# A change to a kernel

A Trainium2 kernel in raw Bass. Each change is traced through the code before it is run; then its result is given, and at the end why.

## The inputs

From the reference program:

~~~python
kernel_name = 'mk_adj_preln_d1_adj_r2_b2a7dd'
_drawn_inputs = setup_inputs
def setup_inputs(seed: int=0):
    np.random.seed(seed)
    _w = jnp.asarray
    def _rec_inputs():
        import jax
        import jax.numpy as jnp
        _gk = jax.random.key(seed)
        x = 7.22e-05 + 1 * jax.random.normal(jax.random.fold_in(_gk, 1), (4096, 512), jnp.float32)
        _a = jax.random.bernoulli(jax.random.fold_in(_gk, 2), 0.00195312, (4096, 4096))
        _a = jnp.logical_or(_a, jnp.swapaxes(_a, -1, -2))
        _a = jnp.logical_or(_a, jnp.eye(4096, dtype=bool))
        _af = _a.astype(jnp.float32)
        adj = _af
        return (x, adj)
    x, adj = _rec_inputs()
    def _L0_gnn_setup():
        import jax, jax.numpy as jnp
        import numpy as np
        N = 4096
        D = 512
        key = jax.random.key(seed)
        ks = jax.random.split(key, 13)
        w_scale = 1.0 / np.sqrt(D)
        inp = {'query': jax.random.normal(ks[0], (N, D), dtype=jnp.float32), 'key': jax.random.normal(ks[1], (N, D), dtype=jnp.float32), 'value': jax.random.normal(ks[2], (N, D), dtype=jnp.float32), 'adj_matrix': jax.random.randint(ks[3], (N, N), 0, 2).astype(jnp.float32), 'Wq': jax.random.normal(ks[4], (D, D), dtype=jnp.float32) * w_scale, 'bq': jax.random.normal(ks[5], (D,), dtype=jnp.float32) * 0.01, 'Wk': jax.random.normal(ks[6], (D, D), dtype=jnp.float32) * w_scale, 'bk': jax.random.normal(ks[7], (D,), dtype=jnp.float32) * 0.01, 'Wv': jax.random.normal(ks[8], (D, D), dtype=jnp.float32) * w_scale, 'bv': jax.random.normal(ks[9], (D,), dtype=jnp.float32) * 0.01, 'Wm': jax.random.normal(ks[10], (D, D), dtype=jnp.float32) * w_scale, 'bm': jax.random.normal(ks[11], (D,), dtype=jnp.float32) * 0.01}
        return inp
    _L0_gnn_all = _L0_gnn_setup()
    _L0_gnn_in = {k: v for k, v in _L0_gnn_all.items() if k in ('key', 'value', 'Wq', 'bq', 'Wk', 'bk', 'Wv', 'bv', 'Wm', 'bm')}
    del _L0_gnn_all
    return {'x': x, 'adj': adj, 'L0_gnn_key': _L0_gnn_in['key'], 'L0_gnn_value': _L0_gnn_in['value'], 'L0_gnn_Wq': _L0_gnn_in['Wq'], 'L0_gnn_bq': _L0_gnn_in['bq'], 'L0_gnn_Wk': _L0_gnn_in['Wk'], 'L0_gnn_bk': _L0_gnn_in['bk'], 'L0_gnn_Wv': _L0_gnn_in['Wv'], 'L0_gnn_bv': _L0_gnn_in['bv'], 'L0_gnn_Wm': _L0_gnn_in['Wm'], 'L0_gnn_bm': _L0_gnn_in['bm']}
def setup_inputs(seed=0):
    import zlib
    import numpy as np
    out = dict(_drawn_inputs(seed))
    spreads = {}
    factors = {'L0_gnn_bq': 64.0, 'L0_gnn_bk': 64.0, 'L0_gnn_bv': 6.089, 'L0_gnn_bm': 5.69}
    for name, (base, spread) in spreads.items():
        noise = np.random.default_rng([zlib.crc32(name.encode()), seed]).standard_normal(out[name].shape)
        drawn = base * np.exp(spread * noise) if base else spread * noise
        out[name] = jnp.asarray(drawn.astype(out[name].dtype))
    for name, factor in factors.items():
        out[name] = (out[name] * factor).astype(out[name].dtype)
    return out
~~~

## The kernel

This version passes the check below. Parts that the changes do not touch are left out, as marked.

~~~python
import concourse.bass as bass
from concourse import mybir
from contextlib import ExitStack
def adjacency_attention(nc, x, adj, key, value, Wq, bq, Wk, bk, Wv, bv, Wm, bm, out):
    fp32 = mybir.dt.float32
    fp16 = mybir.dt.float16
    bf16 = mybir.dt.bfloat16
    i32 = mybir.dt.int32
    ALU = mybir.AluOpType
    ACT = mybir.ActivationFunctionType
    X = mybir.AxisListType.X
    P = 128
# ... lines 13 to 18 left out
    PAIRS = 4
    BLK = 2 * PAIRS
    SB = N // (BLK * P)
    UNITS = SB * G * PAIRS
    SPAN = G * PAIRS
# ... lines 24 to 35 left out
    assert ROOT == 64.0 and ND == 4 and G == 4 and VC == 8 and N == SB * BLK * P
# ... lines 37 to 42 left out
    with ctx:
# ... lines 44 to 50 left out
        qT = sb("qT", [P, PAIRS, OPS, 2, 2, P], fp16)
        qrow = sb("qrow", [P, BLK, D])
        Oacc = sb("Oacc", [P, BLK, D])
# ... lines 54 to 77 left out
        kq = sb("kq", [P, 2])
        ounit = sb("ounit", [P, 1])
        cst = sb("cst", [P, 1])
        mhalf, half = sb("mhalf", [P, 1]), sb("half", [P, 1])
        hscale, eps = sb("hscale", [P, 1]), sb("eps", [P, 1])
        bn = sb("bn", [P, 2, 6])
        mv = sb("mv", [P, 2, 2])
        rstd = sb("rstd", [P, 2, 3])
        cvec = sb("cvec", [P, BLK, 3])
        qst = sb("qst", [P, BLK, 5])
        unit = sb("unit", [P, 2 * BLK])
        per = sb("per", [P, 2 * BLK])
        rs = sb("rs", [P, 2 * BLK, 3])
        mrun, nb = sb("mrun", [P, BLK, G]), sb("nb", [P, BLK, G])
        ps, corr = sb("ps", [P, BLK, G]), sb("corr", [P, BLK, G])
        lsum = sb("lsum", [P, BLK, G])
        rcp = sb("rcp", [P, 2, 2])
        kd = nc.dram_tensor("k_pieces", (G, OPS, P, 4 * CW), fp16, kind="Internal").ap()
        vd = nc.dram_tensor("v_chunks", (G * VC, P, 2 * D), fp16, kind="Internal").ap()
        def bank(name):
            return ctx.enter_context(nc.psum_tensor(name, [P, 512], fp32))
        Sb, Sc, Se = bank("Sb"), bank("Sc"), bank("Se")
        O = [bank("O0"), bank("O1")]
        Mb = [bank("M0"), bank("M1")]
        XB = bank("XB")
        BANK_OF = {1: Sb, 6: Sb, 7: Sb, 2: Sc, 4: Sc, 5: Se, 3: Se}
        A_BANKS = [Sb, Sc, Se, O[0]]
        ones = vin[0:1, 0, 0:P]
        oflat = Oacc[:, :, :].rearrange("p b d -> p (b d)")
        Wq_sb = oflat[:, 0:2048].rearrange("p (k d) -> p k d", k=ND)
        Wk_sb = oflat[:, 2048:4096].rearrange("p (k d) -> p k d", k=ND)
        vflat = Vb[:, :, :, :].rearrange("p v h d -> p (v h d)").bitcast(fp32)
        Wm_sb = vflat[:, 0:2048].rearrange("p (k d) -> p k d", k=ND)
        Wv_sb = vflat[:, 2048:4096].rearrange("p (k d) -> p k d", k=ND)
        WmT = pT[:, :, :, :, :].rearrange("p s h m n -> p (s h m n)").bitcast(fp32).rearrange("p (k d) -> p k d", k=ND)
        reps = ph[:, :, :, :, :].rearrange("p s t h d -> p (s t h d)").bitcast(fp32)
        def rep(i):
            return reps[:, i * ND * P:(i + 1) * ND * P].rearrange("p (k n) -> p k n", k=ND)
        bqrep, bkrep, bvrep = rep(0), rep(1), rep(2)
        kflat = Kb[:, :, :, :, :, :].rearrange("p o s h c n -> p (o s h c n)").bitcast(fp32)
        qflat = qrow[:, :, :].rearrange("p b d -> p (b d)")
        qTflat = qT[:, :, :, :, :, :].rearrange("p r o h c n -> p (r o h c n)").bitcast(fp32)
        zt = [Zb[:, t, :, :].rearrange("p i n -> p (i n)") for t in range(2)]
        K_TILE = [zt[0], zt[1], qflat[:, 0:2048], qflat[:, 2048:4096],
                  kflat[:, 0:2048], kflat[:, 2048:4096], kflat[:, 4096:6144], qTflat[:, 0:2048]]
        V_ORDER = [2, 3, 4, 5, 6, 7, 0, 1]
        v_slots = [oflat[:, 0:2048], oflat[:, 2048:4096], pT[:, :, :, :, :].rearrange("p s h m n -> p (s h m n)").bitcast(fp32)]
        V_TILE = [v_slots[s] for s in (0, 1, 2, 0, 1, 0, 1, 0)]
        V_AFTER = [None, None, None, 0, 1, 3, 4, 5]
        V_BY_ACT, V_BY_DVE = [2, 0, 4, 6, 7], [1, 3, 5]
        K0C = oflat.rearrange("p (t s d) -> p t s d", t=4, s=4)
        KT_BANKS = [O[0], O[1], XB]
        a_scrap = drop[:, :].bitcast(bf16)
        d_scrap = kin[:, :, :].rearrange("p t d -> p (t d)").bitcast(bf16)
        vout = xr[:, :].bitcast(fp16).rearrange("p (h d) -> p h d", h=2)
        JOBS = [("Q", 0), ("Q", 1)]
        EARLY, END = {}, {}
        def add_job(where, it, job):
            where[it] = len(JOBS)
            JOBS.append(job)
        add_job(END, 0, ("Q", 2))
        add_job(END, 1, ("Q", 3))
        for b in range(1, SB):
            for r in range(PAIRS):
                add_job(EARLY, SPAN * (b - 1) + 13 + r, ("Q", b * PAIRS + r))
        JOB_AT = {job: n for n, job in enumerate(JOBS)}
        def job_rows(n):
            kk = (2 * JOBS[n][1]) % BLK
            return qrow[:, kk, :], qrow[:, kk + 1, :]
        KJOBS = [(g, t) for g in range(1, G) for t in range(4)]
        NK = len(KJOBS)
        KJ_AT = {2: [0, 1], 3: [2, 3]}
        for m in range(4, NK):
            KJ_AT[m] = [m]
        ROUNDS = [(0, 2), (2, 4), (4, 6), (6, 7)]
        NR = len(ROUNDS)
        AT_ONE = {1: [(0, 0)], 2: [(0, 1)], 4: [(0, 2)], 5: [(0, 3)]}
        AT_TWO = {0: [(0, 0)], 1: [(0, 1)], 2: [(0, 2)], 3: [(0, 3), (1, 0)], 4: [(1, 1)], 5: [(1, 2)], 6: [(1, 3)]}
        def rounds_at(it, at):
            jobs = KJ_AT.get(it, [])
# ... lines 158 to 167 stand in the diff
            return kin[:, :, :]
        kstage = qh[:, :, :, :].rearrange("p o h d -> p (o h d)").rearrange("p (o h c n) -> p o h c n", o=OPS, h=2, c=2)
        FIRST_IN, FIRST_THROUGH = 6, 4
        IN_AT = {0: [6, 7]}
        THROUGH_AT = {0: [4, 5], 1: [6, 7]}
        for b in range(1, SB):
            for k in range(BLK):
                IN_AT[SPAN * (b - 1) + 4 + k] = [b * BLK + k]
                THROUGH_AT[SPAN * (b - 1) + 5 + k] = [b * BLK + k]
        def out_block(n, i):
            if 0 <= n < UNITS and (n // PAIRS) % G == G - 1:
                return n // SPAN * BLK + 2 * (n % PAIRS) + i
            return None
        LAST = UNITS + 4
        AUX = [("prep", k) for k in range(FIRST_THROUGH)]
        for it in range(LAST):
            if out_block(it - 3, 0) is not None:
                AUX.append(("out", out_block(it - 3, 0)))
            AUX += [("prep", k) for k in THROUGH_AT.get(it, [])]
            if out_block(it - 3, 1) is not None:
                AUX.append(("out", out_block(it - 3, 1)))
        A_PREP = {k: a for a, (w, k) in enumerate(AUX) if w == "prep"}
        A_OUT = {k: a for a, (w, k) in enumerate(AUX) if w == "out"}
        V_CONV = {it: [VC + 2 * (it - 2), VC + 1 + 2 * (it - 2)] for it in range(2, 14)}
        w_in = [sem(f"w_in{k}") for k in range(ND)]
        m_in, wv_in, bm_in, b_in = sem("m_in"), sem("wv_in"), sem("bm_in"), sem("b_in")
        kt_in = [sem(f"kt_in{g}") for g in range(8)]
        vt_in = [sem(f"vt_in{g}") for g in range(8)]
        x_in = [sem(f"x_in{s}") for s in range(2)]
        x2_in = sem("x2_in")
        stored = [sem(f"stored{s}") for s in range(2)]
        adj_in = [sem(f"adj_in{i}") for i in range(2)]
        pT_in = [sem(f"pT_in{k}") for k in range(4)]
        k_in = [sem(f"k_in{o}") for o in range(OPS)]
        kd_out = [sem(f"kd_out{o}") for o in range(OPS)]
        v_in = [sem(f"v_in{s}") for s in range(VS)]
        vd0_out, vd_out = sem("vd0_out"), sem("vd_out")
        vin_in = [sem(f"vin_in{k}") for k in range(2)]
        kin_in = [sem(f"kin_in{k}") for k in range(3)]
        kc, kx_mm, kx_hi, kx_lo, kj_out = sem("kc"), sem("kx_mm"), sem("kx_hi"), sem("kx_lo"), sem("kj_out")
        ho_in = sem("ho_in")
        j_out = [sem(f"j_out{h}") for h in range(2)]
        kt_mm, kt_hi, kt_lo, comb0 = sem("kt_mm"), sem("kt_hi"), sem("kt_lo"), sem("comb0")
        ident_ready, reps_ready = sem("ident_ready"), sem("reps_ready")
        start_mm, start_hi, start_act, start_dve = sem("start_mm"), sem("start_hi"), sem("start_act"), sem("start_dve")
        w_rows = sem("w_rows")
        ksq_a, ksq_d, vsq_a, vsq_d = sem("ksq_a"), sem("ksq_d"), sem("vsq_a"), sem("vsq_d")
        part_max, gm_flat, gm_max, gm_root, gm_all = (sem("part_max"), sem("gm_flat"), sem("gm_max"),
                                                      sem("gm_root"), sem("gm_all"))
        a_small, b_small, k_small, v_small = sem("a_small"), sem("b_small"), sem("k_small"), sem("v_small")
        ounit_ready, gmw = sem("ounit_ready"), sem("gmw")
        v0_hi, v0_lo, v_hi, v_lo = sem("v0_hi"), sem("v0_lo"), sem("v_hi"), sem("v_lo")
        bn_ready, stats_ready, rstd_step, rstd_ready = sem("bn_ready"), sem("stats_ready"), sem("rstd_step"), sem("rstd_ready")
        relu_seen = sem("relu_seen")
        xn_ready, row_hi, h_lo, o_lo, dotted = sem("xn_ready"), sem("row_hi"), sem("h_lo"), sem("o_lo"), sem("dotted")
        proj, m_free = sem("proj"), sem("m_free")
        q_max, q_chain, u_chain, q_scaled = sem("q_max"), sem("q_chain"), sem("u_chain"), sem("q_scaled")
        comb, j_hi, j_lo_p = sem("comb"), sem("j_hi"), sem("j_lo_p")
        prod, pv = sem("prod"), sem("pv")
        snap, cadd, masked, absd, dropd, maxd, nbd = (sem("snap"), sem("cadd"), sem("masked"), sem("absd"),
                                                      sem("dropd"), sem("maxd"), sem("nbd"))
        expd, p_hi, p_lo, lsumd, oacc, rcpd, xr_ready, res = (sem("expd"), sem("p_hi"), sem("p_lo"), sem("lsumd"),
                                                              sem("oacc"), sem("rcpd"), sem("xr_ready"), sem("res"))
        def wait(eng, s, v):
            if v > 0:
                eng.wait_ge(s, v)
        def prod_n(n, p):
            return OPS * n + ORDER.index(p) + 1
        def v_turn(q):
            return sum(1 for k in range(VC, q + 1) if k % VS == q % VS)
        def is_unit(n):
            return 0 <= n < UNITS
        def group(n):
            return (n // PAIRS) % G
        def blk16(n, i):
            return (n // SPAN * BLK + 2 * (n % PAIRS) + i) % (2 * BLK)
        def blk8(n, i):
            return 2 * (n % PAIRS) + i
        block = ctx.enter_context(nc.Block())
        @block.sync
        def _(sp):
# ... lines 249 to 254 left out
            def prep_T(k):
                wait(sp, h_lo, k + 1)
                wait(sp, proj, A_PREP[k] - 1)
                row_T(A_PREP[k])
# ... lines 259 to 270 left out
            def job_send(n, h):
# ... lines 272 to 274 left out
                n0 = (job[1] // PAIRS - 1) * SPAN + 12 + job[1] % PAIRS
# ... lines 276 to 278 left out
                sp.dma_start_transpose(qT[:, job[1] % PAIRS, lo:hi, :, :, :].rearrange("p o h c n -> p (o h c) n"),
                                       qh[:, lo:hi, :, :].rearrange("p o h d -> p (o h d)")).then_inc(j_out[h], 16)
            def k_load(n, p):
                phase = n // PAIRS + 1
                if n % PAIRS != PAIRS - 1 or phase >= SB * G or not is_unit(n):
# ... lines 284 to 298 left out
            def v_load(q):
# ... lines 300 to 302 left out
                if old >= 0:
                    phase, j = old // VC, old % VC
                    wait(sp, pv, 16 * (PAIRS * phase + PAIRS - 1) + VC + j + 1)
# ... lines 306 to 313 left out
            def store(k):
                wait(sp, res, k + 1)
                wait(sp, stored[k % 2], 16 * (k // 2))
                sp.dma_start(out[k * P:(k + 1) * P, :], Oacc[:, k % BLK, :]).then_inc(stored[k % 2], 16)
# ... lines 318 to 353 left out
            for it in range(LAST):
                n, u, v = it, it - 1, it - 2
                p_T(it - 2, 1, 1)
                if it >= 2:
                    for k in IN_AT.get(it - 1, []):
# ... lines 359 to 379 left out
                if v % PAIRS == PAIRS - 1 and v >= 0:
                    v_load(VC * (v // PAIRS + 1))
                    v_load(VC * (v // PAIRS + 1) + 1)
# ... lines 383 to 394 left out
                for k in IN_AT.get(it + 1, []):
# ... lines 396 to 402 left out
                if v % PAIRS == PAIRS - 1 and v >= 0:
                    v_load(VC * (v // PAIRS + 1) + 2)
                    v_load(VC * (v // PAIRS + 1) + 3)
                p_T(u, 1, 0)
                if v % PAIRS == PAIRS - 1 and v >= 0:
                    for j in range(4, VC - 1):
                        v_load(VC * (v // PAIRS + 1) + j)
# ... lines 410 to 412 left out
                if v % PAIRS == PAIRS - 1 and v >= 0:
                    v_load(VC * (v // PAIRS + 1) + VC - 1)
# ... lines 415 to 422 left out
        def _(pool):
# ... lines 424 to 442 left out
            def h_low(k):
                wait(pool, row_hi, A_PREP[k] + 1)
                nc.gpsimd.tensor_tensor(row[:, 1, :], xq[:, k % 2, :], row[:, 0, :], ALU.subtract).then_inc(h_lo, 1)
            def combine(n):
# ... lines 447 to 451 left out
                if n >= PAIRS:
                    pool.wait_ge(kx_mm, NR * NK)
                nc.gpsimd.tensor_tensor(cs[:, 0, :], x1a, x1b, ALU.add).then_inc(comb, 1)
                nc.gpsimd.tensor_tensor(cs[:, 2, :], x0a, x1a, ALU.subtract).then_inc(comb, 1)
                wait(pool, comb, 4 * n + 1)
                nc.gpsimd.tensor_tensor(cs[:, 1, :], cs[:, 0, :], x0a, ALU.subtract).then_inc(comb, 1)
                wait(pool, comb, 4 * n + 3)
                nc.gpsimd.tensor_tensor(cs[:, 3, :], x0b, cs[:, 1, :], ALU.subtract).then_inc(comb, 1)
            def key_combine(m):
                x0, x1 = kin_of(m)[:, 0, :], kin_of(m)[:, 1, :]
                wait(pool, kx_mm, NR * m)
                pool.wait_ge(kin_in[m % 3], 16 * (m // 3 + 1))
                pool.wait_ge(j_lo_p, 3 * PAIRS)
                nc.gpsimd.tensor_tensor(cs[:, 0, :], x1[:, 0:HALF], x0[:, 0:HALF], ALU.subtract).then_inc(kc, 1)
                nc.gpsimd.tensor_tensor(cs[:, 2, :], x1[:, HALF:D], x1[:, 0:HALF], ALU.subtract).then_inc(kc, 1)
                wait(pool, kc, 4 * m + 1)
                nc.gpsimd.tensor_tensor(cs[:, 1, :], x1[:, HALF:D], cs[:, 0, :], ALU.subtract).then_inc(kc, 1)
                wait(pool, kc, 4 * m + 3)
                nc.gpsimd.tensor_tensor(cs[:, 3, :], x0[:, HALF:D], cs[:, 1, :], ALU.subtract).then_inc(kc, 1)
            def q_low(n):
                x0, x1 = job_rows(n)
                dst = qh
                wait(pool, j_hi, 3 * n + 1)
                nc.gpsimd.tensor_tensor(dst[:, 0:2, 1, :], x0.rearrange("p (o d) -> p o d", o=2), dst[:, 0:2, 0, :],
                                        ALU.subtract).then_inc(j_lo_p, 1)
                wait(pool, j_hi, 3 * n + 2)
                nc.gpsimd.tensor_tensor(dst[:, 2, 1, :], x1[:, HALF:D], dst[:, 2, 0, :], ALU.subtract).then_inc(j_lo_p, 1)
                wait(pool, j_hi, 3 * n + 3)
                nc.gpsimd.tensor_tensor(dst[:, 3:7, 1, :], cs[:, :, :], dst[:, 3:7, 0, :], ALU.subtract).then_inc(j_lo_p, 1)
            def mask(n, i):
                wait(pool, cadd, 4 * n + 2 + 2 * i)
                wait(pool, adj_in[i], 16 * (n + 1))
                nc.gpsimd.tensor_tensor(Zb[:, n % 2, i, :], Zb[:, n % 2, i, :], adjb[:, i, :], ALU.mult).then_inc(masked, 1)
            def add_bias(k):
                wait(pool, x2_in, 16 * (k + 1))
                nc.gpsimd.tensor_tensor(xr[:, :], xr[:, :], obias[:, :], ALU.add).then_inc(xr_ready, 1)
            def root_of(c, n):
                pool.wait_ge(gm_max, n)
                nc.gpsimd.tensor_tensor(gmax[0:1, c + 1:c + 2], gmax[0:1, c:c + 1], half[0:1, :], ALU.pow).then_inc(gm_root, 1)
            rstd_of(0)
            rstd_of(1)
            h_low(0)
            h_low(1)
            rstd_of(2)
            rstd_of(3)
            h_low(2)
            h_low(3)
            pool.wait_ge(kt_in[0], 16)
            pool.wait_ge(kt_in[1], 16)
            pool.wait_ge(start_mm, 6)
            k0, k1 = [z.rearrange("p (s d) -> p s d", s=4) for z in zt]
            nc.gpsimd.tensor_tensor(K0C[:, 0, :, :], k1[:, :, 0:HALF], k0[:, :, 0:HALF], ALU.subtract).then_inc(comb0, 1)
            pool.wait_ge(comb0, 1)
            nc.gpsimd.tensor_tensor(K0C[:, 1, :, :], k1[:, :, HALF:D], K0C[:, 0, :, :], ALU.subtract).then_inc(comb0, 1)
            root_of(4, 2)
            nc.gpsimd.tensor_tensor(K0C[:, 2, :, :], k1[:, :, HALF:D], k1[:, :, 0:HALF], ALU.subtract).then_inc(comb0, 1)
            pool.wait_ge(comb0, 2)
            nc.gpsimd.tensor_tensor(K0C[:, 3, :, :], k0[:, :, HALF:D], K0C[:, 1, :, :], ALU.subtract).then_inc(comb0, 1)
            combine(0)
            q_low(0)
            rstd_of(4)
            rstd_of(5)
            h_low(4)
            h_low(5)
            combine(1)
            q_low(1)
            for it in range(LAST):
                n, u = it, it - 1
                if is_unit(u):
                    mask(u, 1)
                if out_block(it - 3, 0) is not None:
                    add_bias(out_block(it - 3, 0))
                if it in EARLY:
                    combine(EARLY[it])
                if it > 0:
                    for k in IN_AT.get(it, []):
                        rstd_of(k)
                if is_unit(n):
                    mask(n, 0)
                if it == 0:
                    for k in IN_AT[0]:
                        rstd_of(k)
                if out_block(it - 3, 1) is not None:
# ... lines 535 to 540 stand in the diff
                    q_low(EARLY[it])
# ... lines 542 to 549 stand in the diff
        def _(pe):
            def split_product(ps_, lhs, rhs, start, stop, onto=False):
                nc.tensor.matmul(ps_, lhs[0], rhs[0], start=start, stop=False, skip_group_check=onto)
                nc.tensor.matmul(ps_, lhs[0], rhs[1], start=False, stop=False, skip_group_check=onto)
                return nc.tensor.matmul(ps_, lhs[1], rhs[0], start=False, stop=stop, skip_group_check=onto)
            def project(a, weights):
                wait(pe, ho_in, 16 * (a + 1))
                if a >= 2:
                    what, k = AUX[a - 2]
                    if what == "prep":
# ... lines 560 to 567 stand in the diff
                last.then_inc(proj, 1)
            def flat_max(c0, cols, n):
                pe.wait_ge(part_max, n)
                for c in range(cols):
                    last = nc.tensor.matmul(XB[0:1, c * P:(c + 1) * P], c0[:, c:c + 1], ident[:, :], start=True, stop=True)
                last.then_inc(gm_flat, 1)
            def spread_max(c, s, n):
                pe.wait_ge(s, n)
                nc.tensor.matmul(XB[:, 300:301], ones, gmax[0:1, c:c + 1], start=True, stop=True).then_inc(gm_all, 1)
            def a_chunk(k):
                pe.wait_ge(w_in[k], 32)
                for s in range(ND):
                    last = nc.tensor.matmul(A_BANKS[s][:, :], Wq_sb[:, k, s * P:(s + 1) * P], Wk_sb[:, k, :],
                                            start=(k == 0), stop=(k == ND - 1))
                    if k == ND - 1:
                        last.then_inc(start_mm, 1)
            a_chunk(0)
            a_chunk(1)
            for k in range(2, ND):
                pe.wait_ge(w_in[k], 32)
            pe.wait_ge(reps_ready, 1)
            for k in range(ND):
                nc.tensor.matmul(O[1][:, :], bkrep[:, k, :], Wq_sb[:, k, :], start=(k == 0), stop=(k == ND - 1))
            for k in range(ND):
                last = nc.tensor.matmul(Mb[1][:, 0:1], bkrep[:, k, :], bqc[:, k:k + 1], start=(k == 0), stop=(k == ND - 1))
            last.then_inc(start_mm, 1)
            a_chunk(2)
            pe.wait_ge(ident_ready, 2)
            flat_max(wmax[:, 0:2], 2, 1)
            spread_max(2, gm_max, 1)
            a_chunk(3)
            pe.wait_ge(a_small, 1)
            for k in range(ND):
                last = nc.tensor.matmul(XB[:, :], bqrep[:, k, :], Wk_sb[:, k, :], start=(k == 0), stop=(k == ND - 1))
            last.then_inc(start_mm, 1)
            pe.wait_ge(start_dve, ND)
            project(0, A_sb)
            pe.wait_ge(w_rows, 1)
            project(1, A_sb)
            project(2, A_sb)
            pe.wait_ge(w_rows, 2)
            flat_max(kst[:, 0:1], 1, 2)
            spread_max(5, gm_root, 1)
            project(3, A_sb)
            def key_transposes(at):
                o = K_OP[ORDER[at]]
                rows = zt[1 if o == 2 else 0].rearrange("p (s d) -> p s d", s=4)
                left = HALF if o in (1, 2) else 0
                if o >= 3:
                    pe.wait_ge(comb0, {3: 1, 4: 2, 5: 3, 6: 4}[o])
                for c in range(2):
                    m = 2 * at + c
                    wait(pe, kt_lo, m - 2)
                    if m == 0:
                        pe.wait_ge(start_dve, ND)
                    if m == 1:
                        pe.wait_ge(w_rows, 1)
                    if m == 2:
                        pe.wait_ge(k_small, 1)
                    for s in range(4):
                        src = rows[:, s, left + c * P:left + (c + 1) * P] if o < 3 else K0C[:, o - 3, s, c * P:(c + 1) * P]
                        last = nc.tensor.transpose(KT_BANKS[m % 3][:, s * P:(s + 1) * P], src, ident[:, :])
                    last.then_inc(kt_mm, 1)
            wmv = Wm_sb.rearrange("f s (e k) -> f s k e", k=ND)
            def weight_transposes():
                pe.wait_ge(m_in, 16)
                pe.wait_ge(kt_lo, 2 * OPS)
                for k in range(ND):
                    if k >= 2:
                        pe.wait_ge(start_act, k - 1)
                    for s in range(ND):
                        last = nc.tensor.transpose(O[k % 2][:, s * P:(s + 1) * P], wmv[:, s, k, :], ident[:, :])
                    last.then_inc(start_mm, 1)
            def b_product(s):
                if s == 0:
                    pe.wait_ge(wv_in, 16)
                if s < 2:
                    pe.wait_ge(start_act, ND)
                else:
                    pe.wait_ge(start_dve, ND + s - 1)
                for k in range(ND):
                    last = nc.tensor.matmul(O[s % 2][:, :], Wv_sb[:, k, s * P:(s + 1) * P], WmT[:, k, :],
                                            start=(k == 0), stop=(k == ND - 1))
                last.then_inc(start_mm, 1)
            def out_bias():
                pe.wait_ge(b_small, 1)
                for k in range(ND):
                    last = nc.tensor.matmul(XB[:, :], bvrep[:, k, :], WmT[:, k, :], start=(k == 0), stop=(k == ND - 1))
                last.then_inc(start_mm, 1)
            def key_round(m, k):
                rows = kin_of(m)
                bank = kx_bank(m, k)
                pe.wait_ge(kin_in[m % 3], 16 * (m // 3 + 1))
                wait(pe, kx_lo, kx_before(m, k) + 1)
# ... lines 662 to 667 stand in the diff
                for o in range(o0, o1):
                    for c in range(2):
                        if o < 3:
                            left = (HALF if o > 0 else 0) + c * P
                            src = rows[:, 1 if o == 2 else 0, left:left + P]
                        else:
                            src = cs[:, o - 3, c * P:(c + 1) * P]
                        at = (2 * (o - o0) + c) * P
                        last = nc.tensor.transpose(bank[:, at:at + P], src, ident[:, :])
                last.then_inc(kx_mm, 1)
            def product(n, p):
                o, phase = K_OP[p], n // PAIRS
                if n % PAIRS == 0:
                    if phase == 0:
                        pe.wait_ge(kt_lo, 2 * (ORDER.index(p) + 1))
                    else:
                        pe.wait_ge(k_in[o], 16 * phase)
                if group(n) == 0:
                    j = JOB_AT[("Q", n // SPAN * PAIRS + n % PAIRS)]
                    pe.wait_ge(j_out[0 if Q_OP[p] < 3 else 1], 16 * (j + 1))
                if p == 1:
                    wait(pe, cadd, 4 * (n - 1) + 3)
                    wait(pe, snap, 4 * (n - 1) + 4)
                elif p == 2:
                    wait(pe, cadd, 4 * n)
                elif p == 5:
                    wait(pe, cadd, 4 * (n - 1) + 2)
                elif p == 6:
                    pe.wait_ge(snap, 4 * n + 1)
                elif p == 3:
                    pe.wait_ge(snap, 4 * n + 2)
                elif p == 7:
                    pe.wait_ge(snap, 4 * n + 3)
                else:
                    pe.wait_ge(cadd, 4 * n + 1)
                fresh = p in (1, 2, 4, 5)
                for c in range(2):
                    last = split_product(BANK_OF[p][:, :].rearrange("p (s n) -> p s n", s=4), [qT[:, n % PAIRS, Q_OP[p], h, c, :] for h in range(2)],
                                         [Kb[:, o, :, h, c, :] for h in range(2)], fresh and c == 0, c == 1, onto=not fresh)
                last.then_inc(prod, 1)
            def values(n, c):
                i, j = c // VC, c % VC
                phase = n // PAIRS
                if j % 4 == 0:
                    pe.wait_ge(pT_in[2 * i + j // 4], 16 * (n + 1))
                if j == 0:
                    wait(pe, oacc, 2 * (n - 1) + i + 1)
                if i == 0 and n % PAIRS == 0:
                    if phase == 0:
                        pe.wait_ge(v0_lo, j // 4 + 1)
                    else:
                        q = phase * VC + j
                        pe.wait_ge(v_in[q % VS], 16 * v_turn(q))
                last = split_product(O[i][:, :], [pT[:, 2 * i + j // 4, h, j % 4, :] for h in range(2)],
                                     [Vb[:, (phase * VC + j) % VS, h, :] for h in range(2)], j == 0, j == VC - 1)
                last.then_inc(pv, 1)
            for it in range(LAST):
                n, v = it, it - 2
                c = 0
                for at, p in enumerate(ORDER):
                    if it == 0:
                        if at == 0:
                            key_transposes(0)
                            key_transposes(1)
                        if at + 2 < OPS:
                            key_transposes(at + 2)
                    if is_unit(n):
                        product(n, p)
                    for _ in range(AFTER[at]):
                        if is_unit(v):
                            values(v, c)
                        c += 1
                    for m, k in rounds_at(it, at):
                        key_round(m, k)
                    if at == 1 and it == 1:
                        b_product(2)
                        b_product(3)
                        out_bias()
                    if at == 2 and out_block(it - 3, 0) is not None:
                        project(A_OUT[out_block(it - 3, 0)], B_sb)
                    if at == 3 and it > 1:
                        for k in THROUGH_AT.get(it, []):
                            project(A_PREP[k], A_sb)
                    if at == 5 and out_block(it - 3, 1) is not None:
                        project(A_OUT[out_block(it - 3, 1)], B_sb)
                if it == 0:
                    project(A_PREP[4], A_sb)
                    project(A_PREP[5], A_sb)
# ... lines 756 to 760 left out
                if it == 1:
                    project(A_PREP[6], A_sb)
                    project(A_PREP[7], A_sb)
# ... lines 764 to 767 left out
        def _(act):
# ... lines 769 to 779 left out
            def relu(k):
                wait(act, xn_ready, k + 1)
                wait(act, ho_in, 16 * A_PREP[k])
# ... lines 783 to 785 left out
            def q_scale(k):
                wait(act, q_chain, 4 * k + 4)
                nc.scalar.activation(qrow[:, k % BLK, :], qrow[:, k % BLK, :], ACT.Copy, scale=qst[:, k % BLK, 4:5])\
# ... lines 789 to 802 left out
            def job_high(n):
# ... lines 804 to 807 left out
                if n >= PAIRS:
                    act.wait_ge(kj_out, 16 * NK)
# ... lines 810 to 820 left out
            def round_high(m, k):
                act.wait_ge(kx_mm, NR * m + k + 1)
                for h in range(2):
                    act.wait_ge(j_out[h], 16 * PAIRS)
# ... lines 825 to 839 left out
            nc.scalar.activation(cst[:, :], Mb[1][:, 0:1], ACT.Copy, scale=1.0 / ROOT).then_inc(w_rows, 1)
# ... lines 841 to 847 left out
            nc.scalar.activation(qbias[:, :], XB[:, :], ACT.Copy, scale=ast[:, 6:7]).then_inc(w_rows, 1)
# ... lines 849 to 860 left out
            def adj_load(n, i):
                if is_unit(n):
                    wait(act, masked, 2 * (n - 1) + i + 1)
                    b = n // SPAN * BLK + 2 * (n % PAIRS) + i
# ... lines 865 to 867 left out
            def kin_load(m):
                if m >= NK:
                    return
                g, t = KJOBS[m]
                if m > 2:
                    act.wait_ge(kx_mm, NR * (m - 1 if m > 3 else 0) + 2)
# ... lines 874 to 885 left out
            def k_send(m):
                act.wait_ge(kx_lo, NR * m + NR)
# ... lines 888 to 922 left out
            def o_high(k):
                act.wait_ge(rcpd, 2 * k + 2)
                wait(act, ho_in, 16 * A_OUT[k])
                nc.scalar.activation(row[:, 0, :], Oacc[:, k % BLK, :], ACT.Copy, scale=rcp[:, k % 2, 1:2]).then_inc(row_hi, 1)
# ... lines 927 to 931 left out
            def rounds_high(it, *ats):
                for at in ats:
                    for m, k in rounds_at(it, at):
                        round_high(m, k)
                        if k == NR - 1 and m in (0, 2):
                            k_send(m)
            for it in range(LAST):
# ... lines 939 to 982 left out
                if it > 3 and it in KJ_AT:
                    kin_load(KJ_AT[it][-1] + 1)
# ... lines 985 to 1003 left out
                for k in THROUGH_AT.get(it, []):
                    q_scale(k)
                for k in IN_AT.get(it, []):
# ... lines 1007 to 1018 left out
                if it in KJ_AT:
                    k_send(KJ_AT[it][-1])
# ... lines 1021 to 1038 left out
        def _(dve):
# ... lines 1040 to 1050 left out
            def dot(k):
                dve.wait_ge(h_lo, k + 1)
                dve.wait_ge(w_rows, 1)
                wait(dve, u_chain, 2 * (k - BLK) + 2)
                nc.vector.tensor_tensor_reduce(out=xq[:, k % 2, :], in0=xq[:, k % 2, :], in1=wrow[:, :], scale=1.0,
                                               scalar=cst[:, 0:1], op0=ALU.mult, op1=ALU.add,
                                               accum_out=cvec[:, k % BLK, 2:3]).then_inc(dotted, 1)
            def evict_q(k):
                a, kk = A_PREP[k], k % BLK
                dve.wait_ge(proj, a + 1)
                if k < BLK:
                    dve.wait_ge(w_rows, 2)
                    dve.wait_ge(ksq_a, 4)
                else:
                    dve.wait_ge(j_lo_p, 3 * ((k - BLK) // 2 + 1))
                nc.vector.tensor_tensor(qrow[:, kk, :], Mb[a % 2][:, :], qbias[:, :], ALU.add).then_inc(m_free, 1)
                dve.wait_ge(m_free, k + 1)
# ... lines 1068 to 1077 left out
            def units(k):
                kk, u16 = k % BLK, k % (2 * BLK)
# ... lines 1080 to 1101 left out
            def widest(c, n, cols):
                dve.wait_ge(gm_flat, n)
                return nc.vector.tensor_reduce(gmax[0:1, c:c + cols], XB[0:1, 0:cols * P].rearrange("p (c n) -> p c n", c=cols), X, ALU.max)
# ... lines 1105 to 1122 left out
            scale_of(ast, a_small, XB[:, 300:301], 2.0 ** -40, 2 * TOP / D, D / (2 * TOP) / HS)
# ... lines 1124 to 1148 left out
            def round_low(m, k):
                dve.wait_ge(kx_hi, NR * m + k + 1)
                o0, o1 = ROUNDS[k]
                nc.vector.scalar_tensor_tensor(out=kstage[:, o0:o1, 1, :, :].rearrange("p o c n -> p o (c n)"),
# ... lines 1153 to 1155 left out
                                               op0=ALU.mult, op1=ALU.subtract).then_inc(kx_lo, 1)
# ... lines 1157 to 1184 left out
            scale_of(kst, k_small, XB[:, 300:301], 2.0 ** -40, TOPQ, 1.0 / (TOPQ * TOPQ * ROOT))
# ... lines 1186 to 1200 left out
            def scale_b():
# ... lines 1202 to 1206 left out
                scale_of(bst, b_small, XB[:, 300:301], 2.0 ** -40, 2 * TOP / D, D / (2 * TOP))
            def bias_out():
                dve.wait_ge(start_mm, 15)
                dve.wait_ge(bm_in, 16)
                nc.vector.tensor_tensor(obias[:, :], XB[:, :], obias[:, :], ALU.add).then_inc(start_dve, 1)
            def value_scale():
# ... lines 1213 to 1217 left out
                scale_of(vst, v_small, XB[:, 300:301], 2.0 ** -40, 2 * TOP, 1.0 / (2 * TOP))
# ... lines 1219 to 1268 left out
            def collect(n, i):
# ... lines 1270 to 1273 left out
                if g == 0:
                    b = n // SPAN
                    if b > 0:
                        dve.wait_ge(stored[kk % 2], 16 * (((b - 1) * BLK + kk) // 2 + 1))
                    if n in (2, 3):
                        dve.wait_ge(kx_mm, NR * n)
# ... lines 1280 to 1290 left out
            def o_low(k):
                dve.wait_ge(row_hi, A_OUT[k] + 1)
                nc.vector.scalar_tensor_tensor(out=row[:, 1, :], in0=Oacc[:, k % BLK, :], scalar=rcp[:, k % 2, 1:2], in1=row[:, 0, :],
                                               op0=ALU.mult, op1=ALU.subtract).then_inc(o_lo, 1)
            def residual(k):
# ... lines 1296 to 1300 left out
                nc.vector.scalar_tensor_tensor(out=Oacc[:, k % BLK, :], in0=Mb[a % 2][:, :], scalar=ounit[:, :], in1=xr[:, :],
                                               op0=ALU.mult, op1=ALU.add).then_inc(res, 1)
            for it in range(LAST):
# ... lines 1304 to 1307 left out
                if it > 1:
                    for k in IN_AT.get(it - 1, []):
# ... lines 1310 to 1332 left out
                if it > 0:
                    for k in IN_AT.get(it, []):
# ... lines 1335 to 1345 left out
                if it > 1:
                    for k in IN_AT.get(it, []):
                        normalise(k)
                    for k in THROUGH_AT.get(it, []):
# ... lines 1350 to 1421 left out
~~~

## The check

Each version is built for the chip and then run in the instruction-level simulator with its race detector on. The run must end, and the outputs must be finite and agree with the reference within bounds. A version can fail by a data race, a semaphore race, a deadlock, NaN or inf, wrong values, a read of memory that it has not written, or a refusal by the build. The simulator fills memory that was never written with NaN and refuses most reads of bytes that still belong to an earlier tile.

## Change 1, to the kernel above

~~~diff
--- before.py
+++ after.py
@@ -158,10 +158,15 @@
             where = AT_TWO if len(jobs) == 2 else AT_ONE if jobs else {}
             return [(jobs[a], k) for a, k in where.get(at, [])]
         def kx_bank(m, k):
-            return [XB, Mb[0], Mb[1]][(NR * m + k) % 3] if m < 4 else XB
+            if m < 4:
+                return [XB, Mb[0], Mb[1]][(NR * m + k) % 3]
+            return XB if k % 2 == 0 else Mb[kx_side(m)]
+        def kx_side(m):
+            through = THROUGH_AT.get(m, [])
+            return 1 - A_PREP[through[0]] % 2 if through else 0
         def kx_before(m, k):
             r = NR * m + k
-            return r - 3 if m < 4 else (15 if (m, k) == (4, 0) else r - 1)
+            return r - 3 if m < 4 else (15 if m == 4 and k < 2 else r - 2)
         def kin_of(m):
             if m in (1, 2):
                 return Oacc[:, 2 + 2 * m:4 + 2 * m, :]
@@ -535,6 +540,9 @@
                     add_bias(out_block(it - 3, 1))
                 for m in KJ_AT.get(it, [])[1:]:
                     key_combine(m)
+                if it > 1:
+                    for m in KJ_AT.get(it + 1, [])[:1]:
+                        key_combine(m)
                 for k in IN_AT.get(it, []):
                     h_low(k)
                 if it in EARLY:
@@ -542,8 +550,8 @@
                 if it in END:
                     combine(END[it])
                     q_low(END[it])
-                for m in KJ_AT.get(it + 1, [])[:1]:
-                    key_combine(m)
+                if it == 1:
+                    key_combine(0)
                 if it == 1:
                     root_of(6, 4)
         @block.tensor
@@ -560,8 +568,8 @@
                         pe.wait_ge(m_free, k + 1)
                     else:
                         pe.wait_ge(res, k + 1)
-                if a in (BLK, BLK + 1):
-                    pe.wait_ge(kx_lo, NR * PAIRS)
+                if a >= BLK and what == "prep":
+                    pe.wait_ge(kx_lo, NR * min(NK, k - BLK + 5))
                 for f in range(ND):
                     last = split_product(Mb[a % 2][:, :], [ho[:, a % 2, h, f, :] for h in range(2)],
                                          [weights[:, h, f, :] for h in range(2)], f == 0, f == ND - 1)
@@ -662,6 +670,8 @@
                 if m == 0 and k == 0:
                     pe.wait_ge(m_free, BLK)
                     pe.wait_ge(v_small, 1)
+                if m > 4 and k == 1:
+                    pe.wait_ge(m_free, BLK + m - 5)
                 if k > 0:
                     pe.wait_ge(kc, 4 * m + min(2 * k, 4))
                 o0, o1 = ROUNDS[k]
~~~

### Trace

**Step 1. The hunks.**
- `kx_bank`: for m ≥ 4, even rounds stay on XB and odd rounds go to `Mb[kx_side(m)]`. `kx_side` is new and reads `THROUGH_AT` and `A_PREP`.
- `kx_before`: the `kx_lo` distance for m ≥ 4 becomes two rounds, with 15 for (4,0) and (4,1).
- Pool loop: for it > 1 the first key job of it+1 is combined before `h_low` (buffers `cs`, `row`; semaphores `kc`, `kx_mm`, `h_lo`). `key_combine(0)` stays at it = 1.
- `project`: the `kx_lo` wait for a in (8, 9) becomes one for a ≥ 8 under `what == "prep"`, using `k`.
- `key_round`: for m > 4, k = 1 adds `m_free >= BLK + m - 5`.

**Step 2. Names and indices.** `THROUGH_AT` and `A_PREP` are assigned below `kx_side`, but it is a closure called only inside the engine bodies, so both exist by then. `KJ_AT` is 2:[0,1], 3:[2,3], then m at it = m up to 11. `THROUGH_AT` gives k = 8..15 at it = 5..12. `out_block(it-3)` first exists at it = 15, so `A_PREP[k] = k` up to 15. The sides are m=4: 0; m=5 (a=8): 1; m=6 (a=9): 0; m=11 (a=14): 1. In iteration m the projection uses bank (m+3)%2 and the odd rounds use the other.

**Step 3. XB reuse.** `wait(pe, kx_lo, kx_before(m, k) + 1)` gives:
- (4,0): 16, all earlier rounds lowered.
- (4,2): r=18, so 17, meaning (4,0) is lowered.
- (5,0): r=20, so 19, meaning (4,2) is lowered.
- (11,2): r=46, so 45, meaning (11,0) is lowered.

`round_low` waits on `kx_hi` of its own round, so a lowered round has been read by both engines. XB holds together.

**Step 4. Odd rounds against each other.** (4,1) waits 16. (4,3) has r=19 and waits 18, which is (4,1) lowered. (5,1) has r=21 and waits 20; (5,3) waits 22. Each matches the previous user of its bank among the rounds. The readers' bank operands in `round_high` and `round_low` are left out; m < 4 already rotated banks through `kx_bank`.

**Step 5. Does an odd round overwrite a projection not yet evicted?** Before (m,1) the bank last held `project(m+2)` from iteration m-1. Its eviction raises `m_free` to m+3, since `evict_q(k)` brings the count to k+1. The new wait is 8+m-5 = m+3: 8 for m=5, 9 for m=6, 14 for m=11. (m,3) follows (m,1) on PE. For (4,1) on Mb[0], `m_free >= BLK` was waited on at (0,0), and no projection lies between. The counts are exact.

**Step 6. Does a projection overwrite a round not yet read?** The `k` in the new `project` wait is not that of a: `what, k = AUX[a - 2]`. For a=8, k=6 and the wait is 4·3 = 12; for a=9 it is 16; for a=15, k=13, it is 40. Yet project(8) writes Mb[0], last used by (4,3), whose lowering is count 20. The wait looks eight too small.

PE's own stream fills the gap. `AT_ONE` puts k=1 at at=2, and `project(A_PREP[k], A_sb)` stands at at=3. In iteration 5, (5,1) has waited for 20 first. In iteration 6, (6,1) has waited for 24 before project(9). In iteration 11, (11,1) waited for 44 before project(14). Iterations 5 to 11 are covered by program order on the waiting engine.

**Step 7. The tail, project(15) at it = 12.** No round runs there. project(15) writes Mb[1], which (11,3) used; its lowering is count 48, while the explicit wait is 40. `m_free >= 14` does not supply it.

Before project(15) at at=3, `product(12, p)` runs four times. n=12 has n%4 == 0 and phase 3, so each waits `k_in[o] >= 48`. That load brings group 3, `KJOBS` m = 8..11, and `k_send(11)` begins with `act.wait_ge(kx_lo, NR * m + NR)`, i.e. 48. So the chain is lowering, send, load, product, project. The load's `kj_out` wait is in left-out lines, but without it the load would race its own data in DRAM. Given that wait, the bank is free. Later projections (a=16 at it=15) come after this on PE.

**Step 8. Does an extra wait on PE close a cycle?** (m,1) now needs `evict_q(m+2)`. ACT runs `q_scale(m+2)` in iteration m-1, waiting on `q_chain` that follows the eviction, and reaches `round_high(m, ·)` only in iteration m. So the eviction cannot stand behind `round_low(m,0)` on DVE, or the earlier version would have stopped. The eviction needs `proj >= m+3`, from PE iteration m-1. The `project` waits are never stronger than what PE has already met, apart from count 48 reached through step 7. No cycle appears.

**Step 9. Pool reordering.** it=1 still runs combine(3), q_low(3), key_combine(0), then `root_of(6, 4)`. it=2 runs jobs 1 then 2, and it=3 runs 3 then 4, with no `IN_AT` entry, so nothing moves. At it=4, `key_combine(5)` now precedes `h_low(8)`; it waits `kx_mm >= 20` and `kin_in[2] >= 32`.

Could PE's (4,3) need `h_low(8)`? It needs `kx_lo >= 18`, hence rounds from ACT and DVE. project(8) needs h_low(8) only in iteration 5. The SP code under `IN_AT.get(it - 1)` runs in its iteration 5, after the loads PE needs for iteration 4. `kin_load(5)` stands in ACT's iteration 4 before the `IN_AT` block and needs `kx_mm` 18 and `kc` 20, which Pool reaches in its iteration 3. DVE also has an `IN_AT.get(it - 1)` block at it=5; the bodies are left out, so the place of `dot(8)` relative to `round_low(4,1)` is not printed. If `dot` stood in iteration 4 ahead of that lowering, it would hang.

At it=10, `key_combine(11)` waits 44, from PE's iteration 10; project(13) there needs h_low(13) from Pool's iteration 9, issued earlier. Middle and last trips are consistent.

**Step 10. `cs` and `row`.** `key_combine(m)` still waits `kx_mm >= 4m`, so every transpose of the previous job has completed before `cs` is overwritten. `combine` for EARLY jobs starts at it=13, after the last key job. `h_low` writes `row`, which the key path does not touch. Pool touches no PSUM here. The Trainium skill's PSUM page makes two engines in one bank × quadrant an error; steps 3 to 7 keep each PE write behind the last reader of its bank.

**Step 11. Accumulation state.** Rounds now share Mb banks with `project`, whose first product in each bank has start at f == 0. By the same PSUM page, that clears the bank's bits over the written quadrants, so leftover round data is overwritten rather than added to. Transposes into a bank happen only outside an open group, because `project` finishes its group in one run of PE.

**Step 12. Weighing.** The mis-indexed `k` in `project` is the most suspicious place, but (m,1)'s wait covers iterations 5 to 11 and `product(12, ·)` covers the last. The riskiest new access is project(15) on Mb[1] after (11,3), closed by `pe.wait_ge(k_in[o], 16 * phase)` over `act.wait_ge(kx_lo, NR * m + NR)`. The residual risk is a hang through the later `h_low`, decided in unprinted DVE lines. The forecast is a pass.

Verdict before the run: it passes the check (chance of passing: 80 in 100).

### Result

The version passed the check.

## Why change 1 passed

A near version deadlocked:

~~~text
DeadlockException: Deadlock detected!
simulate(): machine quiescent with 12 timeline(s) still parked — deadlock:
  Core 0: PL waits for an instruction of its own.
  Core 0: PL is stuck at I-2027 (TensorTensor, kernel.py:470): j_lo_p (Sem222) is 9 and must be >= 12. PL I-2042 (TensorTensor, kernel.py:480) would add 1, but comes 9 instructions after this wait, on the same engine; 38 more instructions would add to it.
  Core 0: DVE is stuck at I-15116 (TensorScalarPtr, kernel.py:1170): start_hi (Sem181) is 6 and must be >= 7. ACT I-11626 (Activation, kernel.py:840) would add 1, but comes 7 instructions after I-11614, where ACT is stuck; 1 more instruction would add to it.
[cut]
~~~

From that version to this one:

~~~diff
--- before.py
+++ after.py
@@ -541,6 +541,7 @@
                 for m in KJ_AT.get(it, [])[1:]:
                     key_combine(m)
-                for m in KJ_AT.get(it + 1, [])[:1]:
-                    key_combine(m)
+                if it > 1:
+                    for m in KJ_AT.get(it + 1, [])[:1]:
+                        key_combine(m)
                 for k in IN_AT.get(it, []):
                     h_low(k)
@@ -550,4 +551,6 @@
                     combine(END[it])
                     q_low(END[it])
+                if it == 1:
+                    key_combine(0)
                 if it == 1:
                     root_of(6, 4)
~~~

Pool is one in-order instruction stream, so a wait cannot be met by an increment that the same stream issues later; the code and the message decide this. `key_combine` holds `pool.wait_ge(j_lo_p, 3 * PAIRS)`, which is 12. `q_low` adds 3 per job, and job 3 is `END[1]`, combined on Pool in iteration 1. `key_combine(0)` must therefore follow `q_low(END[1])`. The version keeps that with `if it > 1:` on the moved block and `if it == 1: key_combine(0)` after the `END` block.

The near version moved the block for every iteration. At it=1, `KJ_AT.get(2)[:1]` is [0], so `key_combine(0)` came before `q_low(3)`. The message shows this: Pool stuck at I-2027, `j_lo_p` at 9 (three jobs) against 12, with I-2042 coming 9 instructions later on the same engine. DVE at I-15116, waiting on ACT, which is stuck too, is likely downstream; the cut message does not link it to Pool.

From it=2 on, `j_lo_p` has already reached 12, so that wait is met at the earlier place too. The new PSUM bank sharing holds by PE's own waits on `kx_lo` and `m_free`, and for project(15) by the `k_in` chain. A chip run of either version: not run.

The trace in hindsight. The forecast was right. Step 9 lists the deciding order, "combine(3), q_low(3), key_combine(0)", but never names the `j_lo_p` wait of 12 that makes it necessary, so the main deadlock risk was not closed by a reason.
- Step 4: "Each matches the previous user of its bank" is false for (5,1): its wait of 20 covers (4,3) on `Mb[0]`, while (5,1) uses `Mb[1]`, last used by round index 14. It is false for (4,1) too: its wait of 16 reaches round index 15 on XB, while `Mb[0]` was last used by round index 13. Both waits are stronger than needed.
- Step 5: "from iteration m-1" is false for m=5: project(7) runs at it=1. "The bank last held `project(m+2)`" is false there too: rounds of m < 4 used `Mb[1]` after it, the last being round index 14.
- Step 8: "q_scale(m+2) in iteration m-1" is false likewise: q_scale(7) runs at it=1. So is "from PE iteration m-1" for `proj >= m+3`: at m=5 that is project(7), in PE's iteration 1.

Steps 7, 8 and 9 rest partly on left-out lines. The pass settles, for the simulator, the doubts about `dot(8)` and the `k_load` chain.

To carry over. When a block moves earlier in one engine's loop, list every wait inside it and, for the first iteration that runs it, check that no increment it needs is issued by that same engine after the new place.
